# A change to a kernel

A Trainium2 kernel in raw Bass for eight cores. Each change is traced through the code before it is run; then its result is given, and at the end why.

## The inputs

From the reference program:

~~~python
kernel_name = 'mk_hybrid_d1_jaxref_r8_c9af60'
~~~

The reference program's inputs, by name, type and shape, before any split over the cores:

~~~text
L0_attn_a_hidden_states: float32 [8, 256, 128]
L0_attn_a_in_proj_w: float32 [512, 128]
L0_attn_a_conv_w: float32 [256, 1, 4]
L0_attn_a_conv_b: float32 [256]
L0_attn_a_A_log: float32 [4]
L0_attn_a_dt_w: float32 [4, 256]
L0_attn_a_dt_b: float32 [4]
L0_attn_a_B_w: float32 [256, 256]
L0_attn_a_C_w: float32 [256, 256]
L0_attn_a_D: float32 [4]
L0_attn_a_ln_w: float32 [256]
L0_attn_a_ln_b: float32 [256]
L0_attn_a_out_proj_w: float32 [128, 256]
L0_attn_b_W_DQ: float32 [64, 8]
L0_attn_b_W_UQ: float32 [8, 64]
L0_attn_b_W_DKV: float32 [128, 8]
L0_attn_b_W_UKV: float32 [16, 128]
L0_attn_b_W_QR: float32 [64, 8]
L0_attn_b_W_KR: float32 [64, 8]
L0_attn_b_W_O: float32 [8, 8]
L0_attn_b_q_norm_w: float32 [8]
L0_attn_b_k_norm_w: float32 [8]
L0_ffn_shared_w1: float32 [512, 128]
L0_ffn_shared_w2: float32 [128, 512]
L0_ffn_experts_w1: float32 [8, 512, 128]
L0_ffn_experts_w2: float32 [8, 128, 512]
L0_ffn_gate_w: float32 [8, 128]
~~~

## The kernel

This version passes the check below. Parts that the changes do not touch are left out, as marked.

~~~python
from contextlib import ExitStack
import numpy as np
import concourse.bass as bass
from concourse import mybir
F32 = mybir.dt.float32
F32R = mybir.dt.float32r
BF16 = mybir.dt.bfloat16
U32 = mybir.dt.uint32
I32 = mybir.dt.int32
ALU = mybir.AluOpType
ACT = mybir.ActivationFunctionType
AX = mybir.AxisListType
CORES = 8
P = 128
# ... lines 15 to 17 left out
def hybrid_kernel(nc, x, front_w, mamba_w, moe_w, latent_w, low_w, w_o_t, out):
    C, D = x.shape[1], x.shape[2]
    T = C * P
    KI, NH, TAPS = 2, 4, 4
    DI = KI * P
    HP = DI // NH
# ... lines 24 to 26 left out
    H = 16
    HD = D // H
# ... lines 29 to 31 left out
    NSEC = 4
# ... lines 33 to 37 left out
    assert C == 2 and D == P and HALF == T and NE == 8
    with ExitStack() as ctx:
        def sb(name, shape, dt=F32, stack=ctx):
            return stack.enter_context(nc.sbuf_tensor(name, shape, dt))
        def sem(name):
            return ctx.enter_context(nc.semaphore(name))
        PS = ctx.enter_context(nc.psum_tensor("PS", [P, 8, 512], F32))
        X = sb("X", [P, C, D])
# ... lines 46 to 49 left out
        xn = sb("xn", [P, C, D])
# ... lines 51 to 60 left out
        front_s = sb("front_s", [P, front_w.shape[1]])
        mamba_s = sb("mamba_s", [P, mamba_w.shape[1]])
        latent_s = sb("latent_s", [P, 3 * HD])
        low_s = sb("low_s", [64, 4 * HD])
        w_o_s = sb("w_o_s", [HD, HD])
# ... lines 66 to 69 left out
        w_in_s = field(front_s, 2 * DI)
        conv_w_s = field(front_s, KI * TAPS).rearrange("p (k t) -> p k t", k=KI)
        conv_b_s = field(front_s, KI)
        skip_s = field(front_s, KI)
        at[0] = 0
        dt_w_s = field(mamba_s, KI * NH).rearrange("p (k h) -> p k h", k=KI)
        bc_s = field(mamba_s, 2 * KI * DI)
        w_out_s = field(mamba_s, KI * D).rearrange("p (k n) -> p k n", k=KI)
        gate_w_s = field(mamba_s, NE)
        a_log_s, dt_b_s = (field(mamba_s, NH) for _ in range(2))
        ln_ws_s, ln_bs_s = (field(mamba_s, KI) for _ in range(2))
        qn_s, kn_s = (field(mamba_s, HD) for _ in range(2))
        small = sb("small", [HD, NSEC * HD])
        av = sb("av", [HD, HD])
# ... lines 84 to 102 left out
        gates = sb("gates", [P, NE, C])
        gates_t = sb("gates_t", [C * NE, P])
        gates_d = [nc.dram_tensor(f"gates_d{m}", (C * NE, P), F32).ap() for m in range(2)]
        mamba = ExitStack()
        raw = sb("raw", [P, 1 + NE, 2, HID], stack=mamba)
        xn_t = sb("xn_t", [P, TAPS - 1 + T], stack=mamba)
        w_tap = sb("w_tap", [P, TAPS, P], stack=mamba)
        conv_o = sb("conv_o", [P, T], stack=mamba)
        xs_t = sb("xs_t", [P, KI, T], stack=mamba)
# ... lines 112 to 118 stand in the diff
        c_t = sb("c_t", [P, KI, T], stack=mamba)
        skip_d = sb("skip_d", [P, KI, P], stack=mamba)
        wo_w = sb("wo_w", [P, KI, D], stack=mamba)
        wo_b = sb("wo_b", [P, KI, D], stack=mamba)
        z_t = sb("z_t", [P, C, DI], stack=mamba)
        dec = sb("dec", [P, NH, DEC], stack=mamba)
        mix = sb("mix", [P, NH, DEC], stack=mamba)
        yst = sb("yst", [P, C, 6], stack=mamba)
        ymv = sb("ymv", [P, C, 2], stack=mamba)
        ylg = sb("ylg", [P, C], stack=mamba)
        yrs = sb("yrs", [P, C], stack=mamba)
        gated = sb("gated", [P, C, DI], stack=mamba)
        g_t = sb("g_t", [P, C, DI], stack=mamba)
        mamba.close()
# ... lines 133 to 152 left out
        s_x = sem("s_x"); s_front = sem("s_front"); s_mw = sem("s_mw"); s_aw = sem("s_aw"); s_out = sem("s_out")
# ... lines 154 to 158 left out
        s_zero = sem("s_zero"); s_xn_ps = sem("s_xn_ps"); s_xnt_a = sem("s_xnt_a"); s_xnt_d = sem("s_xnt_d")
        s_xc_ps = sem("s_xc_ps"); s_z_ps = sem("s_z_ps");
        s_tap_row = sem("s_tap_row"); s_w_tap = sem("s_w_tap"); s_tap = sem("s_tap")
        s_z = sem("s_z"); s_zt_ps = sem("s_zt_ps"); s_zt = sem("s_zt"); s_wo = sem("s_wo");
        s_skip = sem("s_skip"); s_v_ps = sem("s_v_ps")
        s_xs = sem("s_xs"); s_ea = sem("s_ea")
        s_nabs = sem("s_nabs"); s_u = sem("s_u"); s_lg = sem("s_lg")
        s_la = sem("s_la"); s_ab = sem("s_ab"); s_b_ps = sem("s_b_ps"); s_c_ps = sem("s_c_ps"); s_xr_ps = sem("s_xr_ps")
        s_bt = sem("s_bt"); s_ct = sem("s_ct"); s_xdt = sem("s_xdt")
        s_ab_ps = sem("s_ab_ps"); s_dec = sem("s_dec"); s_g_ps = sem("s_g_ps"); s_mix = sem("s_mix")
        s_y_ps = sem("s_y_ps"); s_yst = sem("s_yst"); s_ymv = sem("s_ymv"); s_ylg = sem("s_ylg"); s_yrs = sem("s_yrs")
        s_ob_ps = sem("s_ob_ps"); s_gated = sem("s_gated"); s_gt_ps = sem("s_gt_ps"); s_gt = sem("s_gt"); s_o_ps = sem("s_o_ps")
# ... lines 171 to 178 left out
        m_gated = pair("m_gated"); m_acc = pair("m_acc"); m_acc_ps = pair("m_acc_ps"); m_res = pair("m_res")
        s_aw_ps = sem("s_aw_ps"); s_small = sem("s_small"); s_qrow = sem("s_qrow"); s_small2 = sem("s_small2")
# ... lines 181 to 190 left out
        EARLY = 4
        def rows(c):
            return slice(c * P, (c + 1) * P)
        def m_banks(g):
            return (0, 6) if g == 0 else (4, 2)
        def e_banks(g):
            return (0, 6) if g < NG - 1 else (4, 2)
        def o_bank(g):
            return 7 if g < NG - 1 else 3
        def chunks(n):
            return [slice(0, 2 * T)] if n < UNITS - 1 else [slice(0, T), slice(T, 2 * T)]
        def whole(n, cols):
            return PS[:, n % RING, cols] if n < UNITS - 1 else h_last[:, cols]
        DOWN_BANKS = (4, 6, 7, 5)
# ... lines 205 to 212 stand in the diff
        picked = picks[:, 32:32 + C * NE].rearrange("p (c e) -> p c e", c=C)
        ln_rs = [PS[:, 3 - c, 511:512] for c in range(C)]
        turned = PS[:, 6:6 + C, 0:P]
        def projected(bank, n):
            return PS[:, bank:bank + n, :].rearrange("p i (c n) -> p (i c) n", c=C)[:, :, 0:NSEC * HG * HD]
        def section(b, s):
            n = HG * HD
            return projected(2 * b, 2)[:, :, s * n:(s + 1) * n].rearrange("p t (j e) -> p t j e", j=HG)
        def part(t, b):
            return t[:, TILES // 2 * b:TILES // 2 * (b + 1), :, :]
        def slots(pad, b, first, n):
            return part(pad, b)[:, :, :, first * HD:(first + n) * HD].rearrange("p t j (a e) -> p (t j) a e", a=n)
        def wide(t, b, n):
# ... lines 226 to 232 stand in the diff
            for k in range(1 + NE):
                sp.dma_start(raw[:, k, :, :], moe_w[k]).then_inc(s_raw[k], 16)
            for m in range(2):
                sp.wait_ge(m_gates_t[m], 1)
                sp.dma_start(gates_d[m], gates_t[:, :]).then_inc(m_gates_d[m], 16)
                sp.wait_ge(m_gates_d[m], 16)
                for i, (e0, e1) in enumerate(((0, 2), (2, NE))):
# ... lines 240 to 248 stand in the diff
                pool.wait_ge(s_hi_a, 2 * k + part + 1)
                pool.tensor_tensor(w_lo[:, k, part, :], raw[:, k, part, :], w_hi[:, k, part, :].bitcast(F32),
                                   ALU.subtract).then_inc(s_w_lo, 1)
            def constants():
                pool.memset(ident[:, :], 0.0).then_inc(s_const, 1)
                pool.wait_ge(s_const, 1)
                pool.affine_select(out=ident[:, 0:P], in_=ident[:, 0:P], compare_op=ALU.not_equal, fill=1.0,
                                   base=0, pattern=[[-1, P]], channel_multiplier=1).then_inc(s_ident, 1)
                pool.memset(head_of[:, :], 1.0).then_inc(s_const, 1)
                pool.wait_ge(s_ident, 1)
                pool.tensor_copy(rep8[:, :, :], ident[0:HD, 0:HD].unsqueeze(1).broadcast_to((HD, H, HD))).then_inc(s_rep, 1)
# ... lines 260 to 266 left out
                pool.tensor_tensor(head_in[:, :], head_of[:, 0:2 * HG], head_of[:, 2 * HG:H], ALU.add).then_inc(s_head_in, 1)
                pool.wait_ge(s_head_in, 1)
                pool.tensor_tensor(head_in[:, 0:HG], head_in[:, 0:HG], head_in[:, HG:2 * HG], ALU.add).then_inc(s_head_in, 1)
            def masks():
                pool.iota(iota_i[:, :], pattern=[[1, NE]], base=0, channel_multiplier=0).then_inc(s_const, 1)
                pool.wait_ge(s_const, 5)
                pool.wait_ge(s_zero, 3)
                pool.tensor_copy(iota[:, :], iota_i[:, :]).then_inc(s_const, 1)
                pool.affine_select(out=mask_ts[:, :, :], in_=mask_ts[:, :, :], compare_op=ALU.is_ge, fill=MASKED,
                                   base=0, pattern=[[0, 4], [-1, P]], channel_multiplier=1).then_inc(s_const, 1)
                pool.affine_select(out=mask_st[:, :, :], in_=mask_st[:, :, :], compare_op=ALU.is_ge, fill=MASKED,
# ... lines 278 to 284 stand in the diff
                pool.wait_ge(s_mw, 16)
                for t, by in ((wo_b, ln_bs_s), (wo_w, ln_ws_s)):
                    for k in range(KI):
                        pool.tensor_scalar(t[:, k, :], w_out_s[:, k, :], by[:, k:k + 1], None, ALU.mult).then_inc(s_wo, 1)
            def query_row():
                pool.wait_ge(s_small, 3)
                pool.tensor_tensor(small[:, 3 * HD:4 * HD], small[:, 3 * HD:4 * HD], qn_s[0:HD, :], ALU.mult).then_inc(s_qrow, 1)
            def attention_weights():
                pool.wait_ge(s_wrep, 1)
                pool.wait_ge(s_head_in, 2)
                pool.tensor_tensor(w_all[:, :, :, :], wa_rep[:, :].rearrange("p (s e) -> p s e", s=NSEC).unsqueeze(2)
                                   .broadcast_to((P, NSEC, HG, HD)),
                                   head_in[:, 0:HG].unsqueeze(1).unsqueeze(3).broadcast_to((P, NSEC, HG, HD)),
                                   ALU.mult).then_inc(s_wall, 1)
# ... lines 299 to 307 left out
            def late_keys():
                pool.wait_ge(s_pads, 6)
                pool.wait_ge(s_kt, 1)
                for j in range(HG):
                    lanes = slice(SLOT * j, SLOT * (j + 1))
# ... lines 313 to 315 left out
                for c, at_ in enumerate((0, T)):
                    pool.wait_ge(s_exp, 2 * g + c + 1)
                    pool.affine_select(out=probs[:, g % 3, :, at_:at_ + P], in_=probs[:, g % 3, :, at_:at_ + P],
                                       compare_op=ALU.is_ge, fill=0.0, base=0, pattern=pairs,
                                       channel_multiplier=-1).then_inc(s_seen, 1)
            constants()
            mamba_weights()
            masks()
            output_weights()
# ... lines 325 to 331 stand in the diff
            attention_pads()
            late_keys()
            pool.wait_ge(s_kz_p, HG)
            for g in range(NG - 1):
                hide_future(g)
        @block.scalar
        def _(act):
            def both_logs():
                act.preload_act_table_set("natural_log_exp_and_others")
            def ln_root(n):
                for c in range(C):
                    act.wait_ge(s_mv, C * n + c + 1)
                    act.activation(ln_lg[:, c:c + 1], ln_mv[:, c, 1:2], ACT.Ln, bias=LN_EPS).then_inc(s_ln_lg, 1)
                    act.wait_ge(s_ln_lg, C * n + c + 1)
                    act.activation(ln_rs[c], ln_lg[:, c:c + 1], ACT.Exp, scale=-0.5).then_inc(s_rs, 1)
            def round_high(k, part):
# ... lines 348 to 360 stand in the diff
                act.activation(xs_t[:, 1, :], conv_o[:, :], ACT.Silu).then_inc(s_xs, 1)
                act.wait_ge(s_z_ps, 1)
                act.activation(z_act[:, :, :], PS[:, 4, :].rearrange("p (c n) -> p c n", c=C), ACT.Silu).then_inc(s_z, 1)
                both_logs()
                act.wait_ge(s_nabs, 1)
                act.activation(u[:, :, :], nabs[:, :, :], ACT.Exp).then_inc(s_u, 1)
                act.wait_ge(s_u, 1)
                act.activation(lg[:, :, :], u[:, :, :], ACT.Ln, bias=1.0).then_inc(s_lg, 1)
                act.wait_ge(s_mw, 16)
                act.activation(ea[:, :], a_log_s, ACT.Exp).then_inc(s_ea, 1)
                act.wait_ge(s_la, 1)
                act.activation(AB[:, :, :], la[:, :, :], ACT.Exp, scale=-1.0).then_inc(s_ab, 1)
# ... lines 373 to 393 stand in the diff
                    act.wait_ge(s_ylg, c + 1)
                    act.activation(yrs[:, c:c + 1], ylg[:, c:c + 1], ACT.Exp, scale=-0.5).then_inc(s_yrs, 1)
# ... lines 396 to 401 stand in the diff
                act.copy(wa_rep[:, :], PS[:, 7, 0:NSEC * HD]).then_inc(s_wrep, 1)
                ln_root(1)
                act.preload_act_table(ACT.Silu)
            def moe_act(m):
                if m == 1:
                    ln_root(3)
                    act.preload_act_table(ACT.Silu)
                def hidden(n):
                    act.wait_ge(m_up[m], n + 1)
# ... lines 411 to 417 left out
                act.copy(xt[:, :].rearrange("p (c t) -> p c t", c=C), turned).then_inc(m_xt[m], 1)
# ... lines 419 to 422 left out
                for n in range(2, UNITS):
                    hidden(n)
                    if m == 0 and n in range(3, 3 + 2 * (NE - EARLY)):
                        round_high(EARLY + 1 + (n - 3) // 2, (n - 3) % 2)
            def attn_act():
                both_logs()
                ln_root(2)
                for c in range(C):
                    act.wait_ge(s_xa_ps, c + 1)
                    act.copy(xa_t[:, rows(c)], turned[:, c, :]).then_inc(s_xat, 1)
# ... lines 433 to 442 left out
                def key_high(b):
                    act.wait_ge(s_k2, b + 1)
                    act.copy(slots(k_pad, b, 0, 2).bitcast(F32R), wide(k2, b, 2)).then_inc(s_khi, 1)
                def query_high(b):
                    act.wait_ge(s_q1, b + 1)
                    act.copy(slots(q_pad, b, 0, 3)[:, :, 0:3:2, :].bitcast(F32R), wide(q1, b, 2)).then_inc(s_qhi, 1)
                def value_columns(b):
                    act.wait_ge(s_k2, b + 1)
                    act.copy(part(v_pad, b)[:, :, :, 0:HD], section(b, 2)).then_inc(s_v, 1)
                def turned_keys(g):
                    act.wait_ge(s_kt_ps, 1)
                    for j in range(HG // 2):
                        lanes = slice(SLOT * j, SLOT * (j + 1))
                        act.copy(k_z[lanes, g, j, :], PS[lanes, 4, g * T:(g + 1) * T]).then_inc(s_kz_a, 1)
                def turned_queries(g):
                    act.wait_ge(s_qt_ps, 1)
                    act.copy(q_t[:, 0, g, :], PS[:, 7, g * T:(g + 1) * T]).then_inc(s_qt, 1)
                def queries_out(g):
                    act.wait_ge(s_q2_ps, g + 1)
                    act.copy(q_t[:, 1, g, :], PS[:, 3, 0:T]).then_inc(s_q2, 1)
                def values_out(g):
                    act.wait_ge(s_pv, g + 1)
                    act.copy(o_t[:, g, :], PS[:, o_bank(g), 0:T]).then_inc(s_ot, 1)
# ... lines 466 to 483 left out
                act.copy(k_t[:, :, :], PS[:, 5, :].rearrange("p (g t) -> p g t", g=2)).then_inc(s_kt, 1)
                act.wait_ge(s_qt_ps, 2)
                act.copy(q_t[:, 0, 2:NG, :], PS[:, 3, :].rearrange("p (g t) -> p g t", g=2)).then_inc(s_qt, 1)
                act.wait_ge(s_kt, 1)
                for j in range(HG):
                    lanes = slice(SLOT * j, SLOT * (j + 1))
                    act.copy(k_z[lanes, 2, j, :], k_t[lanes, 0, :]).then_inc(s_kz_a, 1)
# ... lines 491 to 498 left out
                    act.wait_ge(s_e_ps, 2 * g + 1)
                    act.activation(probs[:, g % 3, :, 0:T], PS[:, wide_:wide_ + 2, :].rearrange("p k (j t) -> p (k j) t", j=2),
                                   ACT.Exp).then_inc(s_exp, 1)
                    act.wait_ge(s_e_ps, 2 * g + 2)
                    act.activation(probs[:, g % 3, :, T:DEC], PS[:, narrow, :].rearrange("p (j t) -> p j t", j=HG),
                                   ACT.Exp).then_inc(s_exp, 1)
                values_out(NG - 1)
            mamba_act()
# ... lines 507 to 512 stand in the diff
            def keep_clock(n, bank):
                for _ in range(n):
# ... lines 515 to 526 stand in the diff
                keep_clock(1, 7)
# ... lines 528 to 536 stand in the diff
                    first = TAPS - 1 + c * P
                    mm = pe.matmul(PS[:, 4, c * DI:(c + 1) * DI], xn_t[:, first:first + P], w_in_s[:, DI:2 * DI],
                                   start=True, stop=True)
                mm.then_inc(s_z_ps, 1)
                def rows_of_x(k):
# ... lines 542 to 557 stand in the diff
                    return pe.matmul(PS[:, bank, place * T:(place + 1) * T], bc_s[:, first:first + P], xs_t[:, k, :],
                                     start=k == 0 and place == 0, stop=k == KI - 1 and (place == 1 or bank > 0))
                def turned_decays(half):
                    for h in (2 * half, 2 * half + 1):
                        for c in range(C):
                            at_ = (h % 2) * T + c * P
# ... lines 564 to 579 stand in the diff
                lanes = [slice(HP * i, HP * (i + 1)) for i in range(2)]
                for k in range(KI):
                    pe.wait_ge(s_ct, k + 1)
                    for i in range(2):
                        pe.matmul(PS[:, 4 + 2 * k + i, 0:T], b_t[lanes[i], k, 0:P], c_t[lanes[i], k, :], start=True, stop=True)
                    for i in range(2):
                        pe.matmul(PS[:, 4 + 2 * k + i, T:DEC], b_t[lanes[i], k, P:T], c_t[lanes[i], k, P:T],
                                  start=True, stop=True).then_inc(s_g_ps, 1)
                pe.wait_ge(s_skip, KI)
# ... lines 589 to 601 stand in the diff
                    own = slice(h * HP, (h + 1) * HP)
                    m0 = pe.matmul(PS[:, 0, own], mix[:, h, 0:P], xdt[:, 0, own], start=False, stop=last)
                    if last:
                        m0.then_inc(s_y_ps, 1)
                    pe.matmul(PS[:, 1, own], mix[:, h, P:T], xdt[:, 0, own], start=False, stop=False)
                    m1 = pe.matmul(PS[:, 1, own], mix[:, h, T:DEC], xdt[:, 1, own], start=False, stop=last)
                m1.then_inc(s_y_ps, 1)
                for c in range(C):
# ... lines 610 to 623 stand in the diff
                for c in range(C):
                    pe.wait_ge(s_gated, c + 1)
                    for k in range(KI):
# ... lines 627 to 632 stand in the diff
                    for k in range(KI):
                        mm = pe.matmul(PS[:, 5 + c, 0:D], g_t[:, c, k * P:(k + 1) * P], wo_w[:, k, :],
                                       start=k == 0, stop=k == KI - 1)
                    mm.then_inc(s_o_ps, 1)
                pe.wait_ge(s_small2, 1)
                pe.wait_ge(s_qrow, 1)
# ... lines 639 to 645 stand in the diff
                        pe.wait_ge(s_wrep, 1)
                    for c in range(C):
                        pe.wait_ge(s_xn, C * (1 + 2 * m) + c + 1)
                        pe.transpose(turned[:, c, :], xn[:, c, :], eye).then_inc(m_xt_ps, 1)
                def up_weights(n, i):
                    e, h = n // 2, n % 2
                    return (w[:, e, 0, (2 * h + i) * P:(2 * h + i + 1) * P] for w in (w_hi, w_lo))
                def up_from_high(n, i):
                    o, (hi, lo) = PS[:, n % RING, i * T:(i + 1) * T], up_weights(n, i)
# ... lines 655 to 687 left out
                def logits_of_rows():
                    pe.wait_ge(m_xt[m], 1)
                    for c in range(C):
                        mm = pe.matmul(PS[:, 7, c * NE:(c + 1) * NE], xt[:, rows(c)], gate_w_s, start=True, stop=True)
# ... lines 692 to 716 left out
                for c in range(C):
                    pe.matmul(PS[:, 6 + c, 0:P], acc[:, rows(c)], eye, start=True, stop=False)
                for c in range(C):
                    pe.wait_ge(m_gated[m], NE + c + 1)
                    pe.matmul(PS[:, 6 + c, 0:P], gy[:, NE % 2, rows(c)], eye, start=False, stop=True).then_inc(m_acc_ps[m], 1)
            def attn_pe():
                keep_clock(9, 0)
# ... lines 724 to 727 left out
                for half in range(2):
                    for c in range(C):
                        pe.wait_ge(s_xat, c + 1)
                        for i in (2 * half, 2 * half + 1):
                            strip = slice(i * SLOT, (i + 1) * SLOT)
                            mm = pe.matmul(PS[:, i, c * 2 * P:c * 2 * P + NSEC * HG * HD], xa_t[strip, rows(c)],
                                           w_all[strip, :, :, :].rearrange("p s j e -> p (s j e)"), start=True, stop=True)
                    mm.then_inc(s_qkvm_ps, 1)
                keep_clock(11, 5)
# ... lines 737 to 768 left out
                def second_maxima(g):
                    wide = m_banks(g)[0]
                    for b in range(2):
                        both = PS[:, wide + b, :].rearrange("p (j t) -> p j t", j=2)
                        for c in range(C):
                            mm = pe.matmul(both[:, :, rows(c)], q_t[:, 0, g, P:T], k_z[:, g, 2 * b:2 * b + 2, rows(c)],
# ... lines 775 to 810 left out
                def values(g):
                    if 0 < g < NG - 1:
                        pe.wait_ge(s_ot, g)
                    for c in range(C):
# ... lines 815 to 818 left out
                        for j in range(HG):
                            strip = slice(SLOT * j, SLOT * (j + 1))
# ... lines 821 to 836 left out
                keep_clock(3, 5)
# ... lines 838 to 866 left out
                for half in range(2):
                    for i in range(2):
# ... lines 869 to 873 left out
                        for c in range(C):
                            mm = pe.transpose(PS[:, 4 * half + c, i * P:(i + 1) * P], o_t[:, g, rows(c)], eye)
                    mm.then_inc(s_or, 1)
                keep_clock(12, 6)
# ... lines 878 to 881 left out
        @block.vector
        def _(dve):
            def tile_stats(n, c):
                dve.bn_stats(ln_st[:, c, :], X[:, c, :]).then_inc(s_stats, 1)
                dve.wait_ge(s_stats, C * n + c + 1)
                dve.bn_aggr(ln_mv[:, c, :], ln_st[:, c, :]).then_inc(s_mv, 1)
            def normalise(n):
                for c in range(C):
                    dve.wait_ge(s_rs, C * n + c + 1)
# ... lines 891 to 897 stand in the diff
                for delay in range(1, TAPS):
                    dve.wait_ge(s_tap, delay)
                    dve.scalar_tensor_tensor(conv_o[:, delay:T], PS[:, 3, 0:T - delay],
                                             conv_w_s[:, 1, TAPS - 1 - delay:TAPS - delay], conv_o[:, delay:T],
# ... lines 902 to 907 stand in the diff
                dve.wait_ge(s_u, 1)
                dve.tensor_scalar(w, u[:, :, :], 1.0, None, ALU.add)
                dve.drain()
                dve.scalar_tensor_tensor(e_w, w, -1.0, u[:, :, :], ALU.add, ALU.subtract)
                dve.drain()
                dve.tensor_tensor(r_w, vp[:, :, :], e_w, ALU.subtract)
                dve.wait_ge(s_lg, 1)
                dve.drain()
                dve.tensor_tensor(DT, lg[:, :, :], r_w, ALU.add)
                dve.wait_ge(s_ea, 1)
                dve.drain()
                dve.tensor_tensor(la[:, :, :], DT, ea[:, :].unsqueeze(1).broadcast_to((P, C, NH)), ALU.mult).then_inc(s_la, 1)
                dve.tensor_copy(DT_s[:, :, :], DT)
                dve.drain()
                dve.wait_ge(s_xr_ps, 1)
                dve.tensor_tensor(heads(xdt[:, :, :]), heads(x_rows),
                                  DT_s[:, :, :].unsqueeze(3).broadcast_to((P, C, NH, HP)), ALU.mult).then_inc(s_xdt, 1)
            def heads(t):
                return t.rearrange("p c (h e) -> p c h e", h=NH)
            def decays():
                def decay(h):
                    dve.wait_ge(s_ab_ps, h // 2 + 1)
                    a = PS[:, 2 + h // 2, (h % 2) * T:(h % 2 + 1) * T]
                    dve.tensor_tensor_scan(dec[:, h, 0:T], a, ident[:, :], 0.0, ALU.mult, ALU.add)
                    dve.tensor_tensor_scan(dec[:, h, T:DEC], a[:, P:T], ident[:, 0:P], 0.0, ALU.mult, ALU.add).then_inc(s_dec, 1)
                def weigh(h):
# ... lines 934 to 944 stand in the diff
                    dve.bn_stats(yst[:, c, :], PS[:, c, 0:DI]).then_inc(s_yst, 1)
                for c in range(C):
                    dve.wait_ge(s_yst, c + 1)
                    dve.bn_aggr(ymv[:, c, :], yst[:, c, :]).then_inc(s_ymv, 1)
                for c in range(C):
                    dve.wait_ge(s_ymv, c + 1)
                    dve.scalar_tensor_tensor(gated[:, c, :], PS[:, c, 0:DI], ymv[:, c, 0:1], z_act[:, c, :],
                                             ALU.subtract, ALU.mult).then_inc(s_gated, 1)
            def mamba_dve():
                dve.memset(still[:, :], 0.0).then_inc(s_zero, 1)
# ... lines 955 to 971 stand in the diff
                                         kn_s.unsqueeze(1).broadcast_to((P, HG, HD)), ALU.mult, ALU.mult).then_inc(s_rowk, 1)
                step_sizes()
                decays()
                gate_rows()
                dve.wait_ge(s_ob_ps, C)
                dve.tensor_tensor(X[:, :, :], X[:, :, :], PS[:, 4, 0:C * D].rearrange("p (c n) -> p c n", c=C),
                                  ALU.add).then_inc(s_x1, 1)
                dve.wait_ge(s_yrs, C)
                dve.wait_ge(s_x1, 1)
                for c in range(C):
                    dve.wait_ge(s_o_ps, c + 1)
                    dve.scalar_tensor_tensor(X[:, c, :], PS[:, 5 + c, 0:D], yrs[:, c:c + 1], X[:, c, :],
                                             ALU.mult, ALU.add).then_inc(s_x1, 1)
# ... lines 985 to 987 left out
            def moe_dve(m):
                normalise(1 + 2 * m)
                for c in range(C):
                    dve.wait_ge(m_xt_ps, C * m + c + 1)
                    dve.tensor_copy(XH[:, rows(c)], turned[:, c, :]).then_inc(m_xh[m], 1)
# ... lines 993 to 995 left out
                def low(n):
# ... lines 997 to 1000 left out
                def best():
# ... lines 1002 to 1006 left out
                    dve.drain()
                    dve.tensor_copy(top_s, top[:, :, 0:2])
                    dve.drain()
# ... lines 1010 to 1012 left out
                def pick_experts():
                    dve.drain()
                    dve.tensor_copy(top_if, top_i[:, :, 0:2])
                    dve.wait_ge(s_const, 9)
                    dve.drain()
                    for i in range(2):
                        dve.tensor_tensor(pick[:, i, :, :], iota[:, :].unsqueeze(1).broadcast_to((P, C, NE)),
                                          top_if[:, :, i:i + 1].broadcast_to((P, C, NE)), ALU.is_equal)
                def gate_rows():
                    dve.wait_ge(m_th[m], 1)
                    for i in range(2):
                        dve.tensor_scalar(top_p[:, i, :], th[:, :], 0.5 - i, 0.5, ALU.mult, ALU.add)
                    dve.drain()
                    for i in range(2):
                        dve.tensor_tensor((pick[:, 0, :, :], picked)[i], pick[:, i, :, :],
                                          top_p[:, i, :].unsqueeze(2).broadcast_to((P, C, NE)), ALU.mult)
                    dve.drain()
                    dve.tensor_tensor(gates[:, :, :].rearrange("p e c -> p c e"), pick[:, 0, :, :], picked,
                                      ALU.add).then_inc(m_gates[m], 1)
                def gate(e):
                    dve.wait_ge(m_down[m], 2 * (e + 1))
                    o = PS[:, down_bank(e), 0:T]
                    if e == 0:
                        dve.tensor_copy(acc[:, :], o).then_inc(m_acc[m], 1)
                        dve.drain().then_inc(m_gated[m], 1)
# ... lines 1038 to 1042 left out
                    dve.tensor_tensor(gy[:, e % 2, :], gates_b[:, e - 1, :], o, ALU.mult).then_inc(m_gated[m], 1)
                def add(e):
                    dve.wait_ge(m_gated[m], e + 1)
                    dve.wait_ge(m_acc[m], e)
                    dve.tensor_tensor(acc[:, :], acc[:, :], gy[:, e % 2, :], ALU.add).then_inc(m_acc[m], 1)
                low(0)
                best()
                low(1)
                pick_experts()
                low(2)
                gate_rows()
                low(3)
# ... lines 1055 to 1057 left out
                for n in range(4, UNITS):
# ... lines 1059 to 1062 left out
                    low(n)
                    if n in expert_at:
                        add(expert_at[n])
                gate(NE - 1)
                add(NE - 1)
                dve.wait_ge(m_down[m], UNITS)
                for c in range(C):
                    dve.tensor_tensor(gy[:, NE % 2, rows(c)], gates_b[:, NE - 1, rows(c)], PS[:, down_bank(NE), rows(c)],
                                      ALU.mult).then_inc(m_gated[m], 1)
                for c in range(C):
                    dve.wait_ge(m_acc_ps[m], c + 1)
                    dve.tensor_tensor(X[:, c, :], X[:, c, :], PS[:, 6 + c, 0:P], ALU.add).then_inc(m_res[m], 1)
                if m == 0:
                    for c in range(C):
                        dve.wait_ge(m_res[m], c + 1)
                        tile_stats(2, c)
            def attn_dve():
                normalise(2)
                dve.wait_ge(s_rowk, 1)
                def weigh_keys(b):
                    dve.wait_ge(s_sq, b + 1)
                    dve.tensor_tensor(part(kw, b), section(b, 1), row_k[:, :, :].unsqueeze(1).broadcast_to((P, 4, HG, HD)),
                                      ALU.mult).then_inc(s_kw, 1)
                def mean_squares(b):
                    dve.wait_ge(s_sq, b + 1)
                    dve.tensor_reduce(part(ss, b).rearrange("p t s j -> p (t s j)"),
                                      sq[:, 4 * b:4 * b + 4, :].rearrange("p t (n e) -> p (t n) e", e=HD),
                                      AX.X, ALU.add).then_inc(s_ss, 1)
                def roots(b, s):
                    return part(ss, b)[:, :, s, :].unsqueeze(3).broadcast_to((P, TILES // 2, HG, HD))
                def keys(b):
                    dve.wait_ge(s_kw, b + 1)
                    dve.wait_ge(s_rr, b + 1)
                    dve.tensor_tensor(part(k1, b), part(kw, b), roots(b, 1), ALU.mult)
                    dve.tensor_tensor(part(q1, b), section(b, 0), roots(b, 0), ALU.mult).then_inc(s_q1, 1)
                def rotated(b):
                    dve.drain()
                    dve.tensor_tensor(part(k2, b), part(k1, b), section(b, 3), ALU.add).then_inc(s_k2, 1)
# ... lines 1101 to 1108 left out
                def turned_keys(g):
                    dve.wait_ge(s_kt_ps, 1)
                    for j in range(HG // 2, HG):
                        lanes = slice(SLOT * j, SLOT * (j + 1))
# ... lines 1113 to 1128 left out
                for g in range(NG):
                    wide_, narrow = m_banks(g)
                    dve.wait_ge(s_m_ps, 2 * g + 1)
                    dve.tensor_reduce(neg_max[:, g, 0, :], PS[:, narrow, :].rearrange("p (j t) -> p j t", j=HG), AX.X, ALU.max,
                                      negate=True).then_inc(s_max, 1)
                    dve.wait_ge(s_m_ps, 2 * g + 2)
                    dve.tensor_reduce(neg_max[:, g, 1, :], PS[:, wide_:wide_ + 2, :].rearrange("p k (j t) -> p (k j) t", j=2),
                                      AX.X, ALU.max, negate=True).then_inc(s_max, 1)
# ... lines 1137 to 1150 left out
                def divided(half):
                    dve.wait_ge(s_div, 2 * half + 1)
                    dve.tensor_tensor(o_r[:, half], row_values(half)[:, :, :, 0:HD],
                                      den[:, half].unsqueeze(3).broadcast_to((P, C, H // 2, HD)), ALU.mult).then_inc(s_div, 1)
                def added(half):
                    dve.wait_ge(s_div, 2 * half + 2)
                    own = X[:, :, half * H // 2 * HD:(half + 1) * H // 2 * HD]
                    dve.tensor_tensor(own, own, o_r[:, half].rearrange("p c h e -> p c (h e)"), ALU.add).then_inc(s_ox, 1)
# ... lines 1159 to 1171 left out
def kernel(**inputs):
# ... lines 1173 to 1184 left out
    shared = dict(
        front_w=np.concatenate([a["in_proj_w"].T, on_partitions(a["conv_w"].reshape(-1, a["conv_w"].shape[-1])),
                                on_partitions(a["conv_b"].reshape(-1, 1)),
                                on_partitions(np.repeat(a["D"], a["in_proj_w"].shape[0] // 2 // len(a["D"])).reshape(-1, 1))], axis=1),
# ... lines 1189 to 1201 left out
    args = [nc.dram_tensor(k, in_maps[0][k].shape, F32, kind="ExternalInput").ap()
            for k in ("x", "front_w", "mamba_w", "moe_w", "latent_w", "low_w", "w_o_t")]
# ... lines 1204 to 1207 left out
~~~

## The check

Each version is built for the chip and then run in the instruction-level simulator with its race detector on. The run must end, and the outputs must be finite and agree with the reference within bounds. A version can fail by a data race, a semaphore race, a deadlock, NaN or inf, wrong values, a read of memory that it has not written, or a refusal by the build. The simulator fills memory that was never written with NaN and refuses most reads of bytes that still belong to an earlier tile.

## Change 1, to the kernel above

~~~diff
--- before.py
+++ after.py
@@ -112,7 +112,6 @@
         z_act = sb("z_act", [P, C, DI], stack=mamba)
         xdt = sb("xdt", [P, C, DI], stack=mamba)
         ea = sb("ea", [P, NH], stack=mamba)
-        ones = sb("ones", [1, P], stack=mamba)
         nabs, vp, u, lg, DT_s, la, AB = (sb(f"dt_{n}", [P, C, NH], stack=mamba)
                                          for n in ("nabs", "vp", "u", "lg", "DT", "la", "AB"))
         b_t = sb("b_t", [P, KI, T], stack=mamba)
@@ -205,8 +204,8 @@
         def down_bank(e):
             return DOWN_BANKS[e % len(DOWN_BANKS)]
         x_rows = PS[:, 5:5 + C, 0:KI * P]
-        v, w, e_w, r_w, DT = (PS[:, 3, T + C * NH * i:T + C * NH * (i + 1)].rearrange("p (c h) -> p c h", c=C)
-                              for i in range(5))
+        v, w, e_w, r_w, DT, v_raw = (PS[:, 3, T + C * NH * i:T + C * NH * (i + 1)].rearrange("p (c h) -> p c h", c=C)
+                                     for i in range(6))
         tap_rows = PS[:, 4, :].rearrange("p (t n) -> p t n", t=TAPS)
         picks = PS[:, 5, 384:512]
         top_s, top_if, top_p = (picks[:, 4 * i:4 * (i + 1)].rearrange("p (a b) -> p a b", a=2) for i in range(3))
@@ -226,7 +225,8 @@
             return part(t, b).rearrange("p t j e -> p (t j) e").unsqueeze(2).broadcast_to((P, TILES // 2 * HG, n, HD))
         @block.sync
         def _(sp):
-            sp.dma_start(X[:, :, :], x).then_inc(s_x, 16)
+            sp.dma_start(X[0:P // 2, :, :], x[0:P // 2]).then_inc(s_x, 16)
+            sp.dma_start(front_s[0:P // 2, :], front_w[0:P // 2]).then_inc(s_front, 16)
             sp.dma_start(mamba_s[:, :], mamba_w).then_inc(s_mw, 16)
             for dst, src in ((latent_s, latent_w), (low_s, low_w), (w_o_s, w_o_t)):
                 sp.dma_start(dst[:, :], src).then_inc(s_aw, 16)
@@ -240,9 +240,9 @@
                     sp.dma_start(gates_b[:, e0:e1, :].rearrange("p e t -> p (e t)"),
                                  gates_d[m][C * e0:C * e1, :].rearrange("(o j) p -> o (j p)", o=1)
                                  .broadcast_to((P, (e1 - e0) * T))).then_inc(m_gb[i][m], 16)
-            sp.wait_ge(m_res[1], C)
-            sp.dma_start(out[:, :, :], X[:, :, :]).then_inc(s_out, 16)
-            sp.wait_ge(s_out, 16)
+            sp.wait_ge(m_res[1], 1)
+            sp.dma_start(out[:, 0, :], X[:, 0, :]).then_inc(s_out, 16)
+            sp.wait_ge(s_out, 16 * C)
         @block.gpsimd
         def _(pool):
             def take_low(k, part):
@@ -278,7 +278,7 @@
                                    base=0, pattern=[[0, 4], [1, P]], channel_multiplier=-1).then_inc(s_const, 1)
                 pool.tensor_copy(ident_b[:, :], ident[:, 0:P]).then_inc(s_const, 1)
             def mamba_weights():
-                pool.wait_ge(s_front, 16)
+                pool.wait_ge(s_front, 2 * 16)
                 for k in range(KI):
                     pool.tensor_scalar(skip_d[:, k, :], ident[:, 0:P], skip_s[:, k:k + 1], None, ALU.mult).then_inc(s_skip, 1)
             def output_weights():
@@ -325,7 +325,7 @@
             for k in range(1 + NE):
                 for part in range(2):
                     take_low(k, part)
-                if k == 2:
+                if k == 3:
                     query_row()
                 if k == NE - 1:
                     attention_weights()
@@ -348,13 +348,14 @@
                 act.wait_ge(s_raw[k], 16)
                 act.copy(w_hi[:, k, part, :], raw[:, k, part, :]).then_inc(s_hi_a, 1)
             def mamba_act():
-                act.dma_start(front_s[:, :], front_w).then_inc(s_front, 16)
+                act.dma_start(X[P // 2:P, :, :], x[P // 2:P]).then_inc(s_x, 16)
+                act.dma_start(front_s[P // 2:P, :], front_w[P // 2:P]).then_inc(s_front, 16)
                 both_logs()
                 ln_root(0)
                 act.wait_ge(s_xn_ps, 1)
                 act.copy(xn_t[:, TAPS - 1:TAPS - 1 + P], PS[:, 0, 0:P]).then_inc(s_xnt_a, 1)
                 act.preload_act_table(ACT.Silu)
-                act.wait_ge(s_front, 16)
+                act.wait_ge(s_front, 2 * 16)
                 act.wait_ge(s_xc_ps, 2)
                 act.activation(xs_t[:, 0, :], PS[:, 2, 0:T], ACT.Silu, bias=conv_b_s[:, 0:1]).then_inc(s_xs, 1)
                 act.wait_ge(s_tap, TAPS)
@@ -373,21 +374,19 @@
                 act.wait_ge(s_b_ps, 1)
                 act.copy(b_t[:, :, :], PS[:, 0, :].rearrange("p (q t) -> p q t", q=KI)).then_inc(s_bt, 1)
                 for k in range(KI):
+                    round_high(0, k)
                     act.wait_ge(s_c_ps, k + 1)
                     act.copy(c_t[:, k, :], PS[:, (1, 7)[k], 0:T]).then_inc(s_ct, 1)
-                for k in range(EARLY):
+                for k in range(1, EARLY):
                     for part in range(2):
                         round_high(k, part)
-                    if k == 2:
-                        act.wait_ge(s_aw_ps, 1)
-                        act.copy(small[:, 0:2 * HD], PS[0:HD, 2, 0:2 * HD]).then_inc(s_small, 1)
-                        act.mul(small[:, 3 * HD:4 * HD], PS[0:HD, 2, 3 * HD:4 * HD], HD ** -0.5).then_inc(s_small, 1)
-                        act.copy(av[:, :], PS[0:HD, 2, 4 * HD:5 * HD]).then_inc(s_small, 1)
                 for c in range(C):
                     act.wait_ge(s_zt_ps, c + 1)
                     act.copy(z_t[:, c, :], PS[:, 5 + c, 0:DI]).then_inc(s_zt, 1)
-                act.wait_ge(s_aw_ps, 2)
-                act.copy(small[:, 2 * HD:3 * HD], PS[0:HD, 7, 0:HD]).then_inc(s_small2, 1)
+                act.wait_ge(s_aw_ps, 1)
+                act.copy(av[:, :], PS[0:HD, 7, 4 * HD:5 * HD]).then_inc(s_small, 1)
+                act.mul(small[:, 3 * HD:4 * HD], PS[0:HD, 7, 3 * HD:4 * HD], HD ** -0.5).then_inc(s_small, 1)
+                act.copy(small[:, 0:2 * HD], PS[0:HD, 7, 0:2 * HD]).then_inc(s_small, 1)
                 for c in range(C):
                     act.wait_ge(s_ymv, c + 1)
                     act.activation(ylg[:, c:c + 1], ymv[:, c, 1:2], ACT.Ln, bias=LN_EPS).then_inc(s_ylg, 1)
@@ -396,6 +395,8 @@
                 for c in range(C):
                     act.wait_ge(s_gt_ps, c + 1)
                     act.copy(g_t[:, c, :], PS[:, 2 + c, 0:DI]).then_inc(s_gt, 1)
+                act.wait_ge(s_aw_ps, 2)
+                act.copy(small[:, 2 * HD:3 * HD], PS[0:HD, 7, 5 * HD:6 * HD]).then_inc(s_small2, 1)
                 for part in range(2):
                     round_high(EARLY, part)
                 act.wait_ge(s_aw_ps, 3)
@@ -507,6 +508,8 @@
             moe_act(0)
             attn_act()
             moe_act(1)
+            act.wait_ge(m_res[1], C)
+            act.dma_start(out[:, 1, :], X[:, 1, :]).then_inc(s_out, 16)
         @block.tensor
         def _(pe):
             eye = ident[:, 0:P]
@@ -515,12 +518,13 @@
                     pe.matmul(PS[:, bank, :], still[:, 0:P], still[:, :], start=True, stop=True)
             def mamba_pe():
                 pe.wait_ge(s_zero, 1)
-                keep_clock(7, 7)
+                keep_clock(9, 7)
                 pe.wait_ge(s_ident, 1)
-                pe.wait_ge(s_front, 16)
+                pe.wait_ge(s_front, 2 * 16)
                 for t in range(TAPS):
                     mm = pe.transpose(tap_rows[:, t, :], conv_w_s[:, 0, t:t + 1].broadcast_to((P, P)), eye)
                 mm.then_inc(s_tap_row, 1)
+                keep_clock(2, 7)
                 for c in range(C):
                     pe.wait_ge(s_xn, c + 1)
                     pe.transpose(PS[:, c, 0:P], xn[:, c, :], eye).then_inc(s_xn_ps, 1)
@@ -528,9 +532,9 @@
                 pe.wait_ge(s_xnt_a, 1)
                 pe.wait_ge(s_xnt_d, 1)
                 pe.matmul(PS[:, 3, 0:T], w_in_s[:, P:2 * P], xn_t[:, TAPS - 1:], start=True, stop=True).then_inc(s_xc_ps, 1)
-                pe.wait_ge(s_w_tap, 1)
                 pe.wait_ge(s_zero, 4)
                 for t in range(TAPS):
+                    pe.wait_ge(s_w_tap, t // (TAPS // 2) + 1)
                     mm = pe.matmul(PS[:, 2, 0:T], w_tap[:, t, :], xn_t[:, t:t + T], start=t == 0, stop=t == TAPS - 1)
                 mm.then_inc(s_xc_ps, 1)
                 for c in range(C):
@@ -542,16 +546,14 @@
                     for c in range(C):
                         mm = pe.transpose(x_rows[:, c, k * P:(k + 1) * P], xs_t[:, k, rows(c)], eye)
                     return mm
-                pe.wait_ge(s_xs, 1)
+                pe.wait_ge(s_mw, 16)
+                pe.wait_ge(s_xs, 2)
+                for c in range(C):
+                    for k in range(KI):
+                        mm = pe.matmul(v_raw[:, c, :], xs_t[:, k, rows(c)], dt_w_s[:, k, :], start=c == 0 and k == 0,
+                                       stop=c == C - 1 and k == KI - 1)
+                mm.then_inc(s_v_ps, 1)
                 rows_of_x(0)
-                pe.wait_ge(s_mw, 16)
-                pe.wait_ge(s_zero, 5)
-                pe.wait_ge(s_xs, 2)
-                for c in range(C):
-                    for k in range(KI):
-                        pe.matmul(v[:, c, :], xs_t[:, k, rows(c)], dt_w_s[:, k, :], start=c == 0 and k == 0, stop=False)
-                    mm = pe.matmul(v[:, c, :], ones[0:1, :], dt_b_s[0:1, :], start=False, stop=c == C - 1)
-                mm.then_inc(s_v_ps, 1)
                 rows_of_x(1).then_inc(s_xr_ps, 1)
                 def project(bank, weights, n, place, k):
                     first = (weights * KI + k) * DI + n * P
@@ -564,16 +566,16 @@
                             mm = pe.transpose(PS[:, 2 + half, at_:at_ + P], AB[:, c, h:h + 1].broadcast_to((P, P)), eye)
                     mm.then_inc(s_ab_ps, 1)
                 project(0, 0, 0, 0, 0)
+                project(0, 0, 0, 0, 1)
                 project(0, 0, 1, 1, 0)
-                project(1, 1, 0, 0, 0)
-                project(7, 1, 1, 0, 0)
+                project(0, 0, 1, 1, 1).then_inc(s_b_ps, 1)
                 pe.wait_ge(s_ab, 1)
                 turned_decays(0)
-                project(0, 0, 0, 0, 1)
-                project(0, 0, 1, 1, 1).then_inc(s_b_ps, 1)
+                project(1, 1, 0, 0, 0)
+                project(1, 1, 0, 0, 1).then_inc(s_c_ps, 1)
                 pe.wait_ge(s_xdt, 1)
                 turned_decays(1)
-                project(1, 1, 0, 0, 1).then_inc(s_c_ps, 1)
+                project(7, 1, 1, 0, 0)
                 project(7, 1, 1, 0, 1).then_inc(s_c_ps, 1)
                 pe.wait_ge(s_z, 1)
                 pe.wait_ge(s_bt, 1)
@@ -589,13 +591,13 @@
                 for c in range(C):
                     for k in range(KI):
                         pe.matmul(PS[:, c, k * P:(k + 1) * P], xs_t[:, k, rows(c)], skip_d[:, k, :], start=k == 0, stop=False)
-                pe.wait_ge(s_aw, 16 * 3)
-                pe.wait_ge(s_dec, 2)
-                low = [low_s[:, i * HD:(i + 1) * HD] for i in range(4)]
-                dkv, uk, uv = (latent_s[:, i * HD:(i + 1) * HD] for i in range(3))
-                for i, a, b in ((0, low[0], low[1]), (1, dkv, uk), (3, low[3], low[2]), (4, uv, dkv)):
-                    mm = pe.matmul(PS[0:HD, 2, i * HD:(i + 1) * HD], a, b, start=True, stop=True)
-                mm.then_inc(s_aw_ps, 1)
+                def attention_products():
+                    pe.wait_ge(s_aw, 16 * 3)
+                    low = [low_s[:, i * HD:(i + 1) * HD] for i in range(4)]
+                    dkv, uk, uv = (latent_s[:, i * HD:(i + 1) * HD] for i in range(3))
+                    for i, a, b in ((0, low[0], low[1]), (1, dkv, uk), (3, low[3], low[2]), (4, uv, dkv)):
+                        mm = pe.matmul(PS[0:HD, 7, i * HD:(i + 1) * HD], a, b, start=True, stop=True)
+                    mm.then_inc(s_aw_ps, 1)
                 for h in range(NH):
                     pe.wait_ge(s_mix, h + 1)
                     last = h == NH - 1
@@ -610,14 +612,13 @@
                     for k in range(KI):
                         mm = pe.transpose(PS[:, 5 + c, k * P:(k + 1) * P], z_act[:, c, k * P:(k + 1) * P], eye)
                     mm.then_inc(s_zt_ps, 1)
+                attention_products()
                 def norm_biases(c):
                     pe.wait_ge(s_zt, c + 1)
                     for k in range(KI):
                         mm = pe.matmul(PS[:, 4, c * D:(c + 1) * D], z_t[:, c, k * P:(k + 1) * P], wo_b[:, k, :],
                                        start=k == 0, stop=k == KI - 1)
                     mm.then_inc(s_ob_ps, 1)
-                pe.wait_ge(s_small, 3)
-                pe.matmul(PS[0:HD, 7, 0:HD], av[:, :], w_o_s[:, :], start=True, stop=True).then_inc(s_aw_ps, 1)
                 keep_clock(2, 3)
                 pe.wait_ge(s_wo, KI)
                 norm_biases(0)
@@ -627,6 +628,8 @@
                         mm = pe.transpose(PS[:, 2 + c, k * P:(k + 1) * P], gated[:, c, k * P:(k + 1) * P], eye)
                     mm.then_inc(s_gt_ps, 1)
                 norm_biases(1)
+                pe.wait_ge(s_small, 3)
+                pe.matmul(PS[0:HD, 7, 5 * HD:6 * HD], av[:, :], w_o_s[:, :], start=True, stop=True).then_inc(s_aw_ps, 1)
                 pe.wait_ge(s_wo, 2 * KI)
                 for c in range(C):
                     pe.wait_ge(s_gt, c + 1)
@@ -639,7 +642,7 @@
                 pe.wait_ge(s_rep, 1)
                 pe.matmul(PS[:, 7, 0:NSEC * HD], rep8[:, :, :].rearrange("e h f -> e (h f)"), small[:, :],
                           start=True, stop=True).then_inc(s_aw_ps, 1)
-                keep_clock(7, 1)
+                keep_clock(6, 1)
             def moe_pe(m):
                 def turn_rows():
                     if m == 0:
@@ -891,7 +894,6 @@
                     dve.scalar_tensor_tensor(xn[:, c, :], X[:, c, :], ln_mv[:, c, 0:1], ln_rs[c].broadcast_to((P, D)),
                                              ALU.subtract, ALU.mult).then_inc(s_xn, 1)
             def convolution():
-                dve.wait_ge(s_front, 16)
                 dve.wait_ge(s_xc_ps, 1)
                 dve.tensor_scalar(conv_o[:, :], PS[:, 3, 0:T], conv_w_s[:, 1, TAPS - 1:TAPS], conv_b_s[:, 1:2],
                                   ALU.mult, ALU.add).then_inc(s_tap, 1)
@@ -902,6 +904,8 @@
                                              ALU.mult, ALU.add).then_inc(s_tap, 1)
             def step_sizes():
                 dve.wait_ge(s_v_ps, 1)
+                dve.tensor_tensor(v, v_raw, dt_b_s.unsqueeze(1).broadcast_to((P, C, NH)), ALU.add)
+                dve.drain()
                 dve.tensor_scalar(vp[:, :, :], v, 0.0, None, ALU.max)
                 dve.drain()
                 dve.scalar_tensor_tensor(nabs[:, :, :], vp[:, :, :], -2.0, v, ALU.mult, ALU.add).then_inc(s_nabs, 1)
@@ -934,11 +938,12 @@
                     dve.wait_ge(s_dec, h + 1)
                     dve.wait_ge(s_g_ps, h + 1)
                     dve.tensor_tensor(mix[:, h, :], dec[:, h, :], PS[:, 4 + h, 0:DEC], ALU.mult).then_inc(s_mix, 1)
-                decay(0)
+                for h in range(NH - 1):
+                    decay(h)
+                weigh(0)
+                decay(NH - 1)
                 for h in range(1, NH):
-                    decay(h)
-                    weigh(h - 1)
-                weigh(NH - 1)
+                    weigh(h)
             def gate_rows():
                 for c in range(C):
                     dve.wait_ge(s_y_ps, c + 1)
@@ -955,17 +960,20 @@
                 dve.memset(mask_ts[:, :, :], 0.0).then_inc(s_zero, 1)
                 dve.memset(mask_st[:, :, :], 0.0).then_inc(s_zero, 1)
                 dve.memset(xn_t[:, 0:TAPS - 1], 0.0).then_inc(s_zero, 1)
-                dve.memset(ones[:, :], 1.0).then_inc(s_zero, 1)
-                dve.wait_ge(s_x, 16)
+                dve.wait_ge(s_x, 2 * 16)
                 for c in range(C):
                     tile_stats(0, c)
                 normalise(0)
-                dve.wait_ge(s_front, 16)
+                def tap_weights(first):
+                    own = slice(first, first + TAPS // 2)
+                    dve.tensor_tensor(w_tap[:, own, :], w_in_s[:, 0:P].unsqueeze(1).broadcast_to((P, TAPS // 2, P)),
+                                      tap_rows[:, own, :], ALU.mult).then_inc(s_w_tap, 1)
+                dve.wait_ge(s_front, 2 * 16)
                 dve.wait_ge(s_tap_row, 1)
-                dve.tensor_tensor(w_tap[:, :, :], w_in_s[:, 0:P].unsqueeze(1).broadcast_to((P, TAPS, P)), tap_rows,
-                                  ALU.mult).then_inc(s_w_tap, 1)
+                tap_weights(0)
                 dve.wait_ge(s_xn_ps, 2)
                 dve.tensor_copy(xn_t[:, TAPS - 1 + P:], PS[:, 1, 0:P]).then_inc(s_xnt_d, 1)
+                tap_weights(TAPS // 2)
                 convolution()
                 dve.wait_ge(s_mw, 16)
                 dve.scalar_tensor_tensor(row_k[:, :, :], qn_s.unsqueeze(1).broadcast_to((P, HG, HD)), HD ** -0.5,
~~~

### Trace

1. Hunks in order.
- Allocation: `ones` goes (512 B per partition), so later mamba buffers move down.
- `v_raw`: sixth 8-column view in PSUM bank 3, columns 296 to 303.
- SP: half loads of X and front_s; `out` chunk 0 after `m_res[1]` 1; final wait 32 on s_out.
- Pool: s_front 32; `query_row` at k == 3.
- ACT: the other half loads; `round_high(0, k)` inside the c_t loop; small/av copies from bank 7, after z_t; small2 after g_t; `out` chunk 1 at the end.
- PE: keep_clock counts; s_w_tap waited per tap; v without the bias row; projections reordered; attention products in bank 7, later.
- DVE: one s_front wait dropped, memset of `ones` dropped, s_x 32, w_tap in two halves, bias added by `tensor_tensor`, `decays` reordered.

2. Split loads. s_x receives 16 from SP (partitions 0 to 63) and 16 from ACT (64 to 127). `dve.wait_ge(s_x, 2 * 16)` can pass only with both complete, so neither half can stand in for the other. s_front is the same; the printed waits on Pool, ACT, PE and DVE all say `2 * 16`. ACT issues its DMAs before any wait, so nothing blocks them. The wait dropped in `convolution()` is covered by `dve.wait_ge(s_front, 2 * 16)` earlier on DVE.

3. s_zero. Increments are still 1, mask_ts 2, mask_st 3, xn_t 4; `ones` was 5. The only wait for 5 was in the v block and is removed. Remaining printed waits are 1, 3 and 4, all reachable.

4. w_tap halves. `tap_weights(0)` reads bank 4 columns 0 to 255 after s_tap_row; `tap_weights(2)` reads 256 to 511 after the xn_t copy. PE waits `t // (TAPS // 2) + 1`: t = 0, 1 need 1; t = 2, 3 need 2. Can PE overwrite bank 4 with z while DVE reads it? The z matmuls follow t = 3, hence follow s_w_tap 2. During the second half PE writes banks 3 and 2 only. DVE reaches it without waiting for the convolution, so there is no cycle. The added keep_clock(2, 7) touches only bank 7.

5. v_raw. PE waits s_mw 16 and s_xs 2. The second s_xs increment comes after ACT's `wait_ge(s_tap, TAPS)`, so DVE has finished reading bank 3. (c, k) = (0,0) has start and clears the bank's bits; (0,1) adds on columns 296 to 299; (1,0) finds its bits clear and overwrites; (1,1) adds. The Trainium skill's PSUM page allows exactly this: only the first matmul in a bank starts, with disjoint columns.

6. Bias add. `dve.tensor_tensor(v, v_raw, dt_b_s...)` has one PSUM input, one SBUF input and an fp32 PSUM output, which is legal. dt_b_s is now read on all 128 partitions, where the old code read row 0. The s_mw DMA writes every partition of mamba_s, and DVE waited s_mw before row_k. Does the host put the bias in every row? The packing lines are left out. The neighbouring `a_log_s` field, sliced alike, is read on all partitions by `act.activation(ea[:, :], a_log_s, ...)`; that makes a replicated layout plausible, but it remains unseen. `dve.drain()` separates the write of v from its two readers.

7. Bank 3 while DVE works in it: PE goes on to rows_of_x (banks 5, 6), bank 0, bank 2 and bank 1. It returns to bank 3 in `turned_decays(1)` after `wait_ge(s_xdt, 1)`, which DVE posts after all reads of DT. ACT's work in that interval names banks 4, 0 and 1. No collision.

8. Projections. In bank 0, place 0 k=0 starts, place 0 k=1 adds, place 1 k=0 overwrites on clear bits, place 1 k=1 adds and posts s_b_ps. Banks 1 and 7 each start at k = 0 and add at k = 1. ACT reads bank 1 after s_c_ps 1 while PE writes 3 and 7. PE reuses bank 0 or 1 for skip only after s_bt and s_ct 2. Bank 7 takes G only after s_ct 2.

9. `round_high(0, k)` earlier. s_hi_a still rises in the order (0,0), (0,1), (1,0), ..., so `2 * k + part + 1` holds. It waits s_raw[0], fed by SP without dependence on ACT's later work.

10. decays. Order is decay 0, 1, 2, weigh 0, decay 3, weigh 1, 2, 3. decay(2) needs s_ab_ps 2; PE produces it after s_xdt, which DVE posted in step_sizes. weigh(0) needs s_dec 1 and s_g_ps 1, and G needs only ACT's copies. PE takes s_mix 1 to 4 in order. No cycle forms.

11. Removed `pe.wait_ge(s_dec, 2)` protected bank 2. The products now go to bank 7, after the loop has waited s_mix 4, so DVE's `weigh(3)` read of bank 7 and all scans are over. `keep_clock(2, 3)` and the bank 5/6 transposes also follow s_mix 4.

12. Bank 7 sequence. Four products, columns i = 0, 1, 3, 4, post s_aw_ps 1. ACT copies av, the scaled row and columns 0 to 15, making s_small 3. Could ACT and PE meet in bank 7? PE next writes it after `wait_ge(s_small, 3)`; ACT reads column block 5 after s_aw_ps 2; the rep8 matmul waits `s_small2`. Each start matmul here is a complete product, so cleared bits lose nothing.

13. Deadlock in that stretch. ACT order: rounds 1 to 3, z_t, av/small, ylg, yrs, g_t, small2. PE order: zt, products, norm_biases(0), gated transposes, norm_biases(1), w_o product, then s_gt. ACT's z_t precedes norm_biases(0); s_small precedes g_t; s_gt_ps precedes PE's s_small wait. DVE's gated needs only ymv and z_act. All advance.

14. query_row at k == 3: take_low(3, 1) needs s_hi_a 8, given by EARLY = 4 rounds before s_small. take_low(4) needs `round_high(EARLY, part)`, which ACT issues after s_aw_ps 2; PE gives that without s_qrow. query_row therefore finishes and PE passes `s_qrow`.

15. Output. `m_res[1]` 1 means X chunk 0 is written; ACT waits C for chunk 1, then sends it. s_out gets 16 + 16, and SP waits 32. DVE's remaining write to chunk 1 does not touch chunk 0's bytes.

16. Space shrinks. Later buffers overlay the closed mamba stack, and the 512 B shift changes which bytes meet; those allocations are left out, so this cannot be closed from the printed lines. `raw`, the long-lived one, precedes `ones` and does not move.

17. Weighing: no printed line leads to a failure. The riskiest new access is the bias add into bank 3, ordered before by s_v_ps and after by `pe.wait_ge(s_xdt, 1)`. Residual doubts are the host's dt_b rows and the overlay shift. The forecast is a pass.

Verdict before the run: it passes the check (chance of passing: 88 in 100).

### Result

The version passed the check.

## Why change 1 passed

A near version failed with a data race:

~~~text
PsumBankConflict: PSUM bank conflict (core 0): DVE READ(PS) and the earlier PE WRITE(PS) both use PSUM bank 4, partitions 0-31, and nothing orders them: the earlier instruction is PE instruction #92 and engine DVE is only synchronized with PE instructions through #91.
Prior Instruction I-691 :  PE Matmult wait:S[s_small]>=3 out=[dt.float32@PS_set+2304:[[4096, 8], [1, 8]]] in=[dt.float32@w_o_s_set:[[8, 8], [1, 8]], dt.float32@av_set:[[8, 8], [1, 8]]] start_tensor_calc=True stop_tensor_calc=True tile_size=(32, 32) tile_position=(0, 0)  update:S[s_aw_ps]++1
[cut]
~~~

From that version to this one:

~~~diff
--- before.py
+++ after.py
@@ -397,5 +397,5 @@
                     act.copy(g_t[:, c, :], PS[:, 2 + c, 0:DI]).then_inc(s_gt, 1)
                 act.wait_ge(s_aw_ps, 2)
-                act.copy(small[:, 2 * HD:3 * HD], PS[0:HD, 4, C * D:C * D + HD]).then_inc(s_small2, 1)
+                act.copy(small[:, 2 * HD:3 * HD], PS[0:HD, 7, 5 * HD:6 * HD]).then_inc(s_small2, 1)
                 for part in range(2):
                     round_high(EARLY, part)
@@ -630,5 +630,5 @@
                 norm_biases(1)
                 pe.wait_ge(s_small, 3)
-                pe.matmul(PS[0:HD, 4, C * D:C * D + HD], av[:, :], w_o_s[:, :], start=True, stop=True).then_inc(s_aw_ps, 1)
+                pe.matmul(PS[0:HD, 7, 5 * HD:6 * HD], av[:, :], w_o_s[:, :], start=True, stop=True).then_inc(s_aw_ps, 1)
                 pe.wait_ge(s_wo, 2 * KI)
                 for c in range(C):
~~~

The place most easily broken is the PSUM bank that takes the product `av[:, :], w_o_s[:, :]`. Right before it, `norm_biases(1)` writes bank 4 and posts s_ob_ps. On `dve.wait_ge(s_ob_ps, C)` DVE reads `PS[:, 4, 0:C * D]` into X.

The near version put the product at `PS[0:HD, 4, C * D:C * D + HD]`: columns 256 to 263, disjoint from the 0 to 255 that DVE reads, but in the same bank. The message shows it: I-691 waits s_small 3 and writes offset 2304 = 4 * 512 + 256; it is PE #92, while DVE is synchronized only through #91. The message as shown does not print DVE's instruction, but by the order of the code PE #91 is the last matmul of `norm_biases(1)`, which posts s_ob_ps 2, so the read is the X addition that waits for that count. The wait on s_small orders PE after ACT and does not hold DVE's read.

The deciding rule, from the message and the Trainium skill's PSUM page, is that a PE write and a DVE read of one bank and quadrant need ordering even at disjoint columns.

This version writes `PS[0:HD, 7, 5 * HD:6 * HD]`. ACT's earlier bank 7 copies precede `pe.wait_ge(s_small, 3)`, ACT's read of the product follows `act.wait_ge(s_aw_ps, 2)`, and PE's rep8 product follows `pe.wait_ge(s_small2, 1)`. DVE's last earlier read of bank 7, `weigh(3)`, precedes s_mix 4. The chip itself: not run.

The trace in hindsight. The forecast was right. Step 12 decided it: it follows bank 7 from the four products through s_small, s_aw_ps 2 and s_small2; step 11 adds that `weigh(3)` is over. Together they close the risk the near version shows, though step 17 names the bias add as riskiest.

Step 13, "DVE's gated needs only ymv and z_act": false; the operation also reads `PS[:, c, 0:DI]`, covered by the earlier `dve.wait_ge(s_y_ps, c + 1)`.

Step 4, "PE writes banks 3 and 2 only": not exact; the printed `keep_clock(1, 7)` ahead of `pe.wait_ge(s_xnt_a, 1)` writes bank 7, and nothing orders it before DVE's second half. It does not touch bank 4, so the conclusion stands.

Step 10, "G needs only ACT's copies", leaves out `pe.wait_ge(s_xdt, 1)`, which stands before G in PE's order. DVE posts s_xdt in `step_sizes`, before `decays`, so there is still no cycle.

Steps 6 and 16 rested on left-out lines. The pass settles, for the simulator, that reading the bias on all partitions keeps the outputs within bounds and that the 512 B shift breaks nothing under the check.

To carry over. When a small matmul output is moved into spare columns of a PSUM bank, list every other engine still reading or writing that bank in the same 32-partition quadrant and find the wait that orders each, since disjoint columns do not separate them.
